# A change to a kernel

A Trainium2 kernel in raw Bass. Each change is traced through the code before it is run; then its result is given, and at the end why.

## The inputs

From the reference program:

~~~python
kernel_name = 'mk_xattn_seq_d1_seqx_r4_dbc7b7'
~~~

The reference program's inputs, by name, type and shape:

~~~text
x: float32 [16, 128, 320]
ctx_2048: float32 [16, 128, 512]
L0_xattn_to_q_w: float32 [320, 320]
L0_xattn_to_k_w: float32 [512, 320]
L0_xattn_to_v_w: float32 [512, 320]
L0_xattn_to_k_object_w: float32 [512, 320]
L0_xattn_to_v_object_w: float32 [512, 320]
L0_xattn_to_k_others_w: float32 [512, 320]
L0_xattn_to_v_others_w: float32 [512, 320]
L0_xattn_to_k_ip_w: float32 [512, 320]
L0_xattn_to_v_ip_w: float32 [512, 320]
L0_xattn_to_out_w: float32 [320, 320]
L0_xattn_to_out_b: float32 [320]
~~~

## The kernel

This version passes the check below. Parts that the changes do not touch are left out, as marked.

~~~python
from contextlib import ExitStack
import numpy as np
import concourse.bass as bass
from concourse import mybir
F32 = mybir.dt.float32
F32R = mybir.dt.float32r
BF16 = mybir.dt.bfloat16
ALU = mybir.AluOpType
ACT = mybir.ActivationFunctionType
AX_X = mybir.AxisListType.X
B, S, C, CA = 16, 128, 320, 512
H, HD = 20, 16
G = 4
N_TXT, N_OBJ, N_OTH = 77, 4, 4
N_IP = S - N_TXT - N_OBJ - N_OTH
N_BIG = N_TXT + N_IP
N_SML = N_OBJ
PAIRS = B // 2
T2 = 2 * S
SCALE = 1.0 / float(np.sqrt(HD))
KC = CA // 128
XC = [128, 128, C - 256]
HT = 4
NT = H // HT
SLOTS_Q = [0, 0, 0, 1, 1, 2]
SLOTS_K = [0, 1, 2, 0, 1, 0]
KS = 16 * len(SLOTS_Q)
HH = H // 2
MS = 3 * G
MR = MS * HH
OW = (G + 1) * HD
RELAY = 12 * 16
N_VDMA = 4 * 16
class Pair:
    def __init__(self, index, parity, use):
        self.i, self.par, self.use = index, parity, use
def pair(i):
    return Pair(i, i % 2, i // 2)
def build(nc, xT, xn, cM, cS, wq, wkt, wvt, wki, wvi, wko, wvo, wkh, wvh, wo, bo, ident_d, krow_d, ind_d, out):
    ctx = ExitStack()
    with ctx:
        def sb(name, shape, dt=F32):
            return ctx.enter_context(nc.sbuf_tensor(name, shape, dt))
        def ps(name, shape):
            return ctx.enter_context(nc.psum_tensor(name, shape, F32))
        def sem(name):
            return ctx.enter_context(nc.semaphore(name))
# ... lines 48 to 69 left out
        xb = cS_then_xb[:, :].rearrange("p (b n) -> p b n", b=2)
        qp = sb("qp", [128, 3, 3, T2], BF16)
        kp = sb("kp", [128, 3, 3, 2, S], BF16)
        ksm = sb("ksm", [128, 3, 3, B, 2 * N_SML], BF16)
        qr = sb("qr", [128, 3, T2])
        kr = sb("kr", [128, 3, 2, N_BIG])
        qst = [sb(f"qst{p}", [KS + MS, H, T2], BF16) for p in range(2)]
        kst = [sb(f"kst{p}", [KS + MS, H, T2], BF16) for p in range(2)]
        vbd = sb("vbd", [128, 2, 2, G + 1, C])
        vip = sb("vip", [2 * N_IP, C])
        vsm_then_os = sb("vsm_then_os", [128, 2 * C])
        vsm = vsm_then_os[0:B * N_SML, :].rearrange("p (g n) -> p g n", g=2)
        vs_dram = nc.dram_tensor("vs_dram", (PAIRS, 2, 2 * N_SML, C), F32, kind="Internal").ap()
# ... lines 83 to 85 left out
        mT = sb("mT", [MR, 2, 128], BF16)
        pT = wks_then_pT[:, :].rearrange("p (t j s) -> p t j s", t=NT, j=HT)
        rz = sb("rz", [128, 2, HT, G])
        og = wvs_then_og[:, :].rearrange("p (b h g d) -> p b h g d", b=2, h=H, g=G)
        os = vsm_then_os[:, :].rearrange("p (h y d) -> p h y d", h=H, y=2)
# ... lines 91 to 94 left out
        res = sb("res", [128, 2, C])
        ps_s = [ps(f"ps_s{k}", [128, HT, S]) for k in range(2)]
        ps_t = [ps(f"ps_t{k}", [128, HT, S]) for k in range(2)]
        ps_o = [ps(f"ps_o{k}", [128, 512]) for k in range(2)]
        ps_p = [ps(f"ps_p{k}", [128, 512]) for k in range(2)]
# ... lines 100 to 106 left out
        q_done, k_done, v_done = sem("q_done"), sem("k_done"), sem("v_done")
        q_hi, k_hi, q_rest, k_rest = sem("q_hi"), sem("k_hi"), sem("q_rest"), sem("k_rest")
        q_mid, k_mid, k_small = sem("q_mid"), sem("k_mid"), sem("k_small")
        q_parts, k_parts = sem("q_parts"), sem("k_parts")
        q_st = [sem(f"q_st{p}") for p in range(2)]
        k_st = [sem(f"k_st{p}") for p in range(2)]
        v_put, vip_out = sem("v_put"), sem("vip_out")
        v_in = [sem(f"v_in{p}") for p in range(2)]
# ... lines 115 to 124 left out
        @block.sync
        def _(sp):
            xn_v = xn.rearrange("(p b q) n -> p b q n", b=2, q=S)
            out_v = out.rearrange("(p b q) n -> p b q n", b=2, q=S)
            def addresses(i, *tensors):
                if not isinstance(i, int):
                    for t in tensors:
                        sp.snap(i * (t.size() // t.shape[0]) * 4)
            def load_x_turned(i, p):
                sp.dma_start(xT_sb[:, p, 0:2, :], xT[i, 0:256, :].rearrange("(k p) t -> p k t", p=128)).then_inc(x_in[p], 16)
                sp.dma_start(xT_sb[0:XC[2], p, 2, :], xT[i, 256:C, :]).then_inc(x_in[p], 16)
            def load_tokens(i, p):
                load_x_turned(i, p)
                sp.dma_start(cT_sb[:, p, :, :], cM[i].rearrange("(k p) t -> p k t", p=128)).then_inc(c_in[p], 16)
            def load_next(q):
                addresses(q.i, xT, cM)
                sp.wait_ge(v_done, 3 * (q.i - 1))
                load_tokens(q.i, q.par)
            def stack(q, parts, slots, to, parts_done, done):
                for c in range(2):
                    sp.wait_ge(parts_done, 2 * q.i + 1 + c)
                    for n, part in enumerate(slots):
                        rows = slice(16 * n, 16 * n + 16)
                        if c == 0:
                            sp.dma_start(to[q.par][rows, 0:16, :], parts[:, part, 0:2, :]).then_inc(done[q.par], 16)
                        else:
                            sp.dma_start(to[q.par][rows, 16:H, :], parts[0:XC[2], part, 2, :]).then_inc(done[q.par], 16)
            kp_v = kp[:, :, :, :, :].rearrange("p a c b t -> p a c (b t)")
            def stack_q(q):
                stack(q, qp, SLOTS_Q, qst, q_parts, q_st)
            def stack_k(q):
                sp.wait_ge(k_small, 2 * q.i + 1)
                stack(q, kp_v, SLOTS_K, kst, k_parts, k_st)
            def spread_v(q):
                for g in range(2):
                    k0 = N_BIG + g * N_SML
                    sp.dma_start(vbd[k0:k0 + N_SML, q.par, :, 2 + g, :],
                                 vs_dram[q.i, :, g * N_SML:(g + 1) * N_SML, :].rearrange("b t n -> t b n"))\
                      .then_inc(v_in[q.par], 16)
                sp.wait_ge(vip_out, q.i + 1)
                for b in range(2):
                    sp.dma_start(vbd[N_TXT:N_BIG, q.par, b, 1, :], vip[b * N_IP:(b + 1) * N_IP, :])\
                      .then_inc(v_in[q.par], 16)
            def load_x(a, b):
                sp.dma_start(xn_sb[:, b, :], xn_v[a, b]).then_inc(xn_in[b], 16)
            def store(a, b):
                sp.wait_ge(res_done, 2 * a + b + 1)
                sp.dma_start(out_v[a, b], res[:, b, :]).then_inc(stored[b], 16)
            def step(q, a, first=False):
                if a is not None:
                    if not first:
                        sp.wait_ge(xb_done, 2 * a - 1)
                    load_x(a, 0)
                if q is not None:
                    stack_k(q)
                    stack_q(q)
                if a is not None:
                    if not first:
                        store(a - 1, 1)
                        sp.wait_ge(xb_done, 2 * a)
                    load_x(a, 1)
                if q is not None:
                    if not (isinstance(q.i, int) and q.i < 2):
                        sp.wait_ge(pv_done, 2 * NT * (q.i - 1))
                    spread_v(q)
                if a is not None:
                    store(a, 0)
            sp.dma_start(cS_sb[:, :, :], cS.rearrange("(k p) t -> p k t", p=128)).then_inc(w_ks, 16)
            for g, wk in enumerate((wko, wkh)):
                sp.dma_start(wks_sb[:, g, :, :], wk.rearrange("(k p) n -> p k n", p=128)).then_inc(w_ks, 16)
            sp.dma_start(cT_sb[:, 0, :, :], cM[0].rearrange("(k p) t -> p k t", p=128)).then_inc(c_in[0], 16)
            for g, wk in enumerate((wkt, wki)):
                sp.dma_start(wk_sb[g][:, :, :], wk.rearrange("(k p) n -> p k n", p=128)).then_inc(w_k, 16)
            sp.dma_start(wq_sb[:, 0:2, :], wq[0:256, :].rearrange("(k p) n -> p k n", p=128)).then_inc(w_q, 16)
            sp.dma_start(wq_sb[0:XC[2], 2, :], wq[256:C, :]).then_inc(w_q, 16)
            load_x_turned(0, 0)
            for g, wv in enumerate((wvo, wvh)):
                sp.dma_start(wvs_sb[:, g, :, :], wv.rearrange("(k p) n -> p k n", p=128)).then_inc(w_vs, 16)
            for g, wv in enumerate((wvt, wvi)):
                sp.dma_start(wv_sb[g][:, :, :], wv.rearrange("(k p) n -> p k n", p=128)).then_inc(w_v, 16)
            sp.dma_start(ident[:, :], ident_d).then_inc(consts, 16)
# ... lines 206 to 211 left out
            sp.dma_start(wo_sb[:, 0:2, :], wo[0:256, :].rearrange("(k p) n -> p k n", p=128)).then_inc(w_o, 16)
            sp.dma_start(wo_sb[0:XC[2], 2, :], wo[256:C, :]).then_inc(w_o, 16)
            sp.wait_ge(casts, 3)
            for p in range(2):
                sp.dma_start(kst[p][KS:KS + MS, :, :], krow[:, :].rearrange("r (o t) -> r o t", o=1)
                             .to_broadcast([MS, H, T2])).then_inc(krow_in, 16)
            stack_k(pair(0))
# ... lines 219 to 226 left out
            load_next(pair(2))
            step(pair(1), 0, first=True)
            load_next(pair(3))
            step(pair(2), 1)
# ... lines 231 to 241 left out
        def _(pe):
            def passes(q, plain, halves, m):
                if isinstance(q.i, int) and q.i == 0:
                    return [plain]
                (s, t) = halves
                return [(s[0], t[0]), (s[0], t[1]), (s[1], t[0])]
            def q_chunk(q, to, c):
                w, pairs = XC[c], passes(q, (wq_sb, xT_sb[:, q.par, :, :]), (wq_h, [x[:, :, :] for x in xT_h]), None)
                n = 0
                for wt, xt in pairs:
                    for k in range(3):
                        mm = nc.tensor.matmul(to, wt[0:XC[k], k, c * 128:c * 128 + w], xt[0:XC[k], k, :],
                                              start=(n == 0), stop=(n == 3 * len(pairs) - 1))
                        n += 1
                return mm
            def project_q01(q):
                pe.wait_ge(k_rest, 2 * q.i + 1)
                if isinstance(q.i, int) and q.i == 0:
                    pe.wait_ge(w_q, 32)
                    pe.wait_ge(x_in[0], 32)
                else:
                    pe.wait_ge(x_lo, 2 * q.i)
                for c in range(2):
                    mm = q_chunk(q, ps_p[0][:, c * T2:(c + 1) * T2], c)
                mm.then_inc(q_done, 1)
            def project_q2(q):
                pe.wait_ge(k_rest, 2 * q.i + 2)
                q_chunk(q, ps_p[1][0:XC[2], 0:T2], 2).then_inc(q_done, 1)
            def k_chunk(q, bank, at, c):
                w = XC[c]
                view = ps_p[bank][0:w, at:at + T2].rearrange("p (b t) -> p b t", b=2)
                for g, (t0, n) in enumerate(((0, N_TXT), (N_TXT, N_IP))):
                    rhs = cT_sb[:, q.par, :, 2 * t0:2 * (t0 + n)].rearrange("p k (b t) -> p k b t", b=2)
                    for k in range(KC):
                        mm = nc.tensor.matmul(view[:, :, t0:t0 + n], wk_sb[g][:, k, c * 128:c * 128 + w],
                                              rhs[:, k, :, :], start=(k == 0), stop=(k == KC - 1))
                return mm
            def project_k01(q):
                pe.wait_ge(c_in[q.par], 16 * (q.use + 1))
                if not (isinstance(q.i, int) and q.i == 0):
                    pe.wait_ge(vip_out, q.i)
                k_chunk(q, 0, 0, 0)
                k_chunk(q, 0, T2, 1).then_inc(k_done, 1)
            def project_k2(q):
                if not (isinstance(q.i, int) and q.i == 0):
                    pe.wait_ge(v_put, 2 * q.i)
                k_chunk(q, 1, 0, 2).then_inc(k_done, 1)
            def project_v(q, n):
                if n < 2:
                    pe.wait_ge(q_rest, 2 * q.i + 1 + n)
                else:
                    pe.wait_ge(v_put, 2 * q.i + 1)
                if n == 0 and not (isinstance(q.i, int) and q.i == 0):
# ... lines 295 to 303 left out
                mm.then_inc(v_done, 1)
            def score_tile(a, b, t, fresh):
                n = 2 * a.i + b
                if t >= 2:
# ... lines 308 to 318 left out
            def turn_maxima(a, b):
                n = 2 * a.i + b
                pe.wait_ge(m_parts, n + 1)
                for half in range(2):
                    mm = nc.tensor.matmul(ps_s[1][0:MR, half, :], mp[:, half, :, :, :].rearrange("p a g h -> p (a g h)"),
                                          identb[:, :], start=True, stop=True)
                mm.then_inc(mt_done, 1)
            def exp_tile(a, b, t, fresh):
                n = 2 * a.i + b
                bank = t_bank(b, 1 + t)
# ... lines 329 to 341 left out
                mm.then_inc(t_done, 1)
            def value_tile(a, b, t, fresh):
                n = 2 * a.i + b
                bank = (n0(b) + t) % 2
# ... lines 346 to 356 left out
            def turn_heads(n, b):
                pe.wait_ge(t_exp, NT * n)
                pe.wait_ge(o_sum, n)
                flat = ps_t[t_bank(b, 0)][:, :, :].rearrange("p j t -> p (j t)")
                for c in range(3):
                    mm = nc.tensor.transpose(flat[0:XC[c], c * 128:(c + 1) * 128],
                                             on[:, 1 - b, c * 128:c * 128 + XC[c]], ident[:, :])
                mm.then_inc(ot_done, 1)
            def output(n, b, last=False):
                if not last:
                    pe.wait_ge(t_exp, NT * n + NT - 1)
                pe.wait_ge(ot_out, n)
                flat = ps_t[t_bank(b, NT + 1)][:, :, :].rearrange("p j t -> p (j t)")
                for c in range(3):
                    mm = nc.tensor.matmul(flat[:, 0:C], oT[0:XC[c], 1 - b, c, :], wo_sb[0:XC[c], c, :],
                                          start=(c == 0), stop=(c == 2))
                mm.then_inc(out_done, 1)
            def attend(a, b, fresh, nxt, nb):
                n = 2 * a.i + b
                if nxt is not None:
                    if nb == 0:
                        pe.wait_ge(q_st[nxt.par], RELAY * (nxt.use + 1))
                        pe.wait_ge(k_st[nxt.par], RELAY * (nxt.use + 1))
                    score_tile(nxt, nb, 0, False)
                    score_tile(nxt, nb, 1, False)
                for t in range(NT):
                    value_tile(a, b, t, fresh)
                    if t + 2 < NT:
                        exp_tile(a, b, t + 2, fresh)
                        if nxt is not None:
                            score_tile(nxt, nb, t + 2, False)
                if not fresh:
                    output(n, b)
                if nxt is not None:
                    turn_maxima(nxt, nb)
            def step(q, a, first=False):
                if q is not None:
                    project_k01(q)
                    project_k2(q)
                if not first:
                    turn_heads(2 * a.i, 0)
                exp_tile(a, 0, 0, first)
                if q is not None:
                    project_q01(q)
                exp_tile(a, 0, 1, first)
                if q is not None:
                    project_q2(q)
                attend(a, 0, first, a, 1)
                if q is not None:
                    project_v(q, 0)
                    project_v(q, 1)
                turn_heads(2 * a.i + 1, 1)
                if q is not None:
                    project_v(q, 2)
                for t in range(2):
                    exp_tile(a, 1, t, False)
                attend(a, 1, False, q, 0)
            pe.wait_ge(w_ks, 48)
            pe.wait_ge(casts, 1)
            small_k = ps_s[0][:, :, :].rearrange("p j t -> p (j t)")
            for g in range(2):
                for c in range(3):
                    w = XC[c]
                    view = small_k[0:w, c * 128:(c + 1) * 128].rearrange("p (b r) -> p b r", b=B)
                    rhs = cS_sb[:, :, g * B * N_SML:(g + 1) * B * N_SML].rearrange("p k (b t) -> p k b t", b=B)
# ... lines 422 to 441 left out
            pe.wait_ge(sm_vout, 2)
            pe.wait_ge(q_st[0], RELAY)
            pe.wait_ge(k_st[0], RELAY)
            for t in range(NT):
                score_tile(pair(0), 0, t, True)
# ... lines 447 to 452 left out
            pe.wait_ge(w_o, 32)
            step(pair(1), pair(0), first=True)
            with pe.Fori(0, (PAIRS - 2) // 2) as j:
                step(Pair(2 + 2 * j, 0, 1 + j), Pair(1 + 2 * j, 1, j))
# ... lines 457 to 461 left out
        def _(act):
            def q_high(q, c):
                act.wait_ge(q_done, 2 * q.i + 1 + c)
                if c == 0:
                    if not (isinstance(q.i, int) and q.i == 0):
                        act.wait_ge(q_st[1 - q.par], RELAY * (q.use + q.par))
                    nc.scalar.activation(qp[:, 0, 0:2, :].rearrange("p c t -> p (c t)"), ps_p[0][:, :],
                                         ACT.Copy).then_inc(q_hi, 1)
                else:
                    nc.scalar.activation(qp[0:XC[2], 0, 2, :], ps_p[1][0:XC[2], 0:T2], ACT.Copy).then_inc(q_hi, 1)
            def k_high(q, c):
                act.wait_ge(k_done, 2 * q.i + 1 + c)
                if c == 0:
                    if not (isinstance(q.i, int) and q.i == 0):
                        act.wait_ge(k_st[1 - q.par], RELAY * (q.use + q.par))
                    src = ps_p[0][:, :].rearrange("p (m t) -> p m t", t=S)
                    dst = kp[:, 0, 0:2, :, :].rearrange("p c b t -> p (c b) t")
                    nc.scalar.activation(dst[:, :, 0:N_BIG], src[:, :, 0:N_BIG], ACT.Copy).then_inc(k_hi, 1)
                    small = ksm[:, :, :, :, :].rearrange("p a c (i b) r -> p i (a c) b r", b=2)
                    nc.scalar.activation(kp[:, :, :, :, N_BIG:S].rearrange("p a c b r -> p (a c) b r"),
                                         small[:, q.i, :, :, :], ACT.Copy).then_inc(k_small, 2)
                else:
                    src = ps_p[1][0:XC[2], 0:T2].rearrange("p (m t) -> p m t", t=S)
                    nc.scalar.activation(kp[0:XC[2], 0, 2, :, 0:N_BIG], src[:, :, 0:N_BIG], ACT.Copy).then_inc(k_hi, 1)
            def q_middle(q, c):
                act.wait_ge(q_rest, 2 * q.i + 1 + c)
                rows, cs = (128, slice(0, 2)) if c == 0 else (XC[2], slice(2, 3))
                nc.scalar.activation(qp[0:rows, 1, cs, :], qr[0:rows, cs, :], ACT.Copy).then_inc(q_mid, 1)
            def k_middle(q, c):
                act.wait_ge(k_rest, 2 * q.i + 1 + c)
                rows, cs = (128, slice(0, 2)) if c == 0 else (XC[2], slice(2, 3))
                nc.scalar.activation(kp[0:rows, 1, cs, :, 0:N_BIG].rearrange("p c b t -> p (c b) t"),
                                     kr[0:rows, cs, :, :].rearrange("p c b t -> p (c b) t"), ACT.Copy).then_inc(k_mid, 1)
            def v_text(q, b):
                act.wait_ge(v_done, 3 * q.i + 1 + b)
                nc.scalar.activation(vbd[0:N_TXT, q.par, b, 0, :], ps_p[b][0:N_TXT, 0:C], ACT.Copy).then_inc(v_put, 1)
            def v_image(q):
                act.wait_ge(v_done, 3 * q.i + 3)
                if not (isinstance(q.i, int) and q.i == 0):
                    act.wait_ge(v_in[1 - q.par], N_VDMA * (q.use + q.par))
                nc.scalar.activation(vip[:, :], ps_p[0][0:2 * N_IP, 0:C], ACT.Copy).then_inc(vip_out, 1)
            def heads_out(n, b):
                act.wait_ge(ot_done, n)
                flat = ps_t[t_bank(b, 0)][:, :, :].rearrange("p j t -> p (j t)")
                dst = oT[:, 1 - b, :, :].rearrange("p c t -> p (c t)")
                nc.scalar.activation(dst[:, 0:256], flat[:, 0:256], ACT.Copy)
                nc.scalar.activation(dst[0:XC[2], 256:384], flat[0:XC[2], 256:384], ACT.Copy).then_inc(ot_out, 1)
            def maxima_out(a, b):
                n = 2 * a.i + b
                act.wait_ge(mt_done, n + 1)
                if not (first_pair(a) and b == 0):
                    act.wait_ge(m_st, 16 * n)
                nc.scalar.activation(mT[:, :, :], ps_s[1][0:MR, 0:2, :], ACT.Copy).then_inc(mt_out, 1)
                act.wait_ge(mt_out, n + 1)
                act.dma_start(qst[a.par][KS:KS + MS, :, b * S:(b + 1) * S],
                              mT[:, :, :].rearrange("p f q -> p (f q)")).then_inc(m_st, 16)
            def exponentials(a, b, t, fresh):
                n = 2 * a.i + b
                bank = t_bank(b, 1 + t)
                act.wait_ge(t_done, NT * n + t + 1)
                if not fresh:
                    act.wait_ge(pv_done, NT * (n - 1) + t + 1)
                nc.scalar.activation(pT[:, t, :, :], ps_t[bank][:, :, :], ACT.Exp, scale=SCALE)\
                  .then_inc(t_exp, 1)
            def high_halves(q):
                act.wait_ge(x_in[q.par], 32 * (q.use + 1))
                act.wait_ge(q_done, 2 * q.i)
                nc.scalar.activation(xT_h[0][:, 0:2, :], xT_sb[:, q.par, 0:2, :], ACT.Copy).then_inc(x_hi, 1)
                nc.scalar.activation(xT_h[0][0:XC[2], 2, :], xT_sb[0:XC[2], q.par, 2, :], ACT.Copy).then_inc(x_hi, 1)
            def high_context(q):
                act.wait_ge(c_in[q.par], 16 * (q.use + 1))
                act.wait_ge(v_done, 3 * q.i)
                nc.scalar.activation(cT_h[0][:, :, :], cT_sb[:, q.par, :, :], ACT.Copy).then_inc(c_hi, 1)
            def attend(a, b, fresh, nxt, nb):
                for t in range(2, NT):
                    exponentials(a, b, t, fresh)
                if nxt is not None:
                    maxima_out(nxt, nb)
            def step(q, a, first=False):
                if q is not None:
                    high_halves(q)
                    high_context(q)
                    k_high(q, 0)
                    k_middle(q, 0)
                    k_high(q, 1)
                if not first:
                    heads_out(2 * a.i, 0)
                if q is not None:
                    k_middle(q, 1)
                exponentials(a, 0, 0, first)
                if q is not None:
                    q_high(q, 0)
                exponentials(a, 0, 1, first)
                if q is not None:
                    q_middle(q, 0)
                    q_high(q, 1)
                    q_middle(q, 1)
                attend(a, 0, first, a, 1)
                if q is not None:
                    v_text(q, 0)
                    v_text(q, 1)
                heads_out(2 * a.i + 1, 1)
                exponentials(a, 1, 0, False)
                if q is not None:
                    v_image(q)
                exponentials(a, 1, 1, False)
                attend(a, 1, False, q, 0)
            act.wait_ge(sm_k, 1)
            small_k = ps_s[0][:, :, :].rearrange("p j t -> p (j t)")
            nc.scalar.activation(ksm[:, 0, :, :, :].rearrange("p c b r -> p (c b r)"), small_k[:, 0:384],
                                 ACT.Copy).then_inc(sm_hi, 1)
            act.wait_ge(sm_parts, 1)
            k_high(pair(0), 0)
            k_middle(pair(0), 0)
            k_high(pair(0), 1)
            k_middle(pair(0), 1)
            q_high(pair(0), 0)
            q_middle(pair(0), 0)
            q_high(pair(0), 1)
            q_middle(pair(0), 1)
            for g in range(2):
                act.wait_ge(sm_v, g + 1)
# ... lines 584 to 589 left out
            nc.scalar.activation(wq_h[0][:, 0:2, :], wq_sb[:, 0:2, :], ACT.Copy).then_inc(w_hi, 1)
            nc.scalar.activation(wq_h[0][0:XC[2], 2, :], wq_sb[0:XC[2], 2, :], ACT.Copy).then_inc(w_hi, 1)
            for g in range(2):
                nc.scalar.activation(wv_h[g][0][:, :, :], wv_sb[g][:, :, :], ACT.Copy).then_inc(w_hi, 1)
            step(pair(1), pair(0), first=True)
            with act.Fori(0, (PAIRS - 2) // 2) as j:
                step(Pair(2 + 2 * j, 0, 1 + j), Pair(1 + 2 * j, 1, j))
# ... lines 597 to 600 left out
        def _(dve):
            def q_low(q, c):
                dve.wait_ge(q_hi, 2 * q.i + 1 + c)
                if not (isinstance(q.i, int) and q.i == 0):
                    dve.wait_ge(q_parts, 2 * q.i)
                if c == 0:
                    nc.vector.tensor_tensor(qr[:, 0:2, :].rearrange("p c t -> p (c t)"), ps_p[0][:, :],
                                            qp[:, 0, 0:2, :].rearrange("p c t -> p (c t)"), ALU.subtract).then_inc(q_rest, 1)
                else:
                    nc.vector.tensor_tensor(qr[0:XC[2], 2, :], ps_p[1][0:XC[2], 0:T2], qp[0:XC[2], 0, 2, :],
                                            ALU.subtract).then_inc(q_rest, 1)
            def k_low(q, c):
                dve.wait_ge(k_hi, 2 * q.i + 1 + c)
                if not (isinstance(q.i, int) and q.i == 0):
                    dve.wait_ge(k_parts, 2 * q.i)
                if c == 0:
                    src = ps_p[0][:, :].rearrange("p (m t) -> p m t", t=S)
                    hi = kp[:, 0, 0:2, :, :].rearrange("p c b t -> p (c b) t")
                    dst = kr[:, 0:2, :, :].rearrange("p c b t -> p (c b) t")
                    nc.vector.tensor_tensor(dst, src[:, :, 0:N_BIG], hi[:, :, 0:N_BIG], ALU.subtract).then_inc(k_rest, 1)
                else:
                    src = ps_p[1][0:XC[2], 0:T2].rearrange("p (m t) -> p m t", t=S)
                    nc.vector.tensor_tensor(kr[0:XC[2], 2, :, :], src[:, :, 0:N_BIG], kp[0:XC[2], 0, 2, :, 0:N_BIG],
                                            ALU.subtract).then_inc(k_rest, 1)
            def maxima(a, b, t, fresh):
                n = 2 * a.i + b
                dve.wait_ge(s_done, NT * n + t + 1)
                if t == 0 and not fresh:
                    dve.wait_ge(m_parts, n)
                src, hs = ps_s[t % 2], slice(t * HT, (t + 1) * HT)
                nc.vector.tensor_reduce(nm[:, hs, 0:1], src[:, :, 0:N_TXT], AX_X, ALU.max, negate=True)
                nc.vector.tensor_reduce(nm[:, hs, 1:2], src[:, :, N_TXT:N_BIG], AX_X, ALU.max, negate=True)
                nc.vector.tensor_reduce(nm[:, hs, 2:4], src[:, :, N_BIG:S].rearrange("p j (g t) -> p j g t", g=2),
                                        AX_X, ALU.max, negate=True).then_inc(s_max, 1)
            def split_maxima(a, b, link):
                n = 2 * a.i + b
                nm_v = nm[:, :, :].rearrange("p (h f) g -> p f g h", f=2)
                if link == 0:
                    dve.wait_ge(s_max, NT * (n + 1))
                    nc.vector.tensor_copy(mp[:, :, 0, :, :], nm_v).then_inc(m_chain, 1)
                elif link == 1:
                    dve.wait_ge(m_chain, 3 * n + 1)
                    nc.vector.tensor_tensor(nmr[:, :, :, :], nm_v, mp[:, :, 0, :, :], ALU.subtract).then_inc(m_chain, 1)
                elif link == 2:
                    dve.wait_ge(m_chain, 3 * n + 2)
                    nc.vector.tensor_copy(mp[:, :, 1, :, :], nmr[:, :, :, :]).then_inc(m_chain, 1)
                else:
                    dve.wait_ge(m_chain, 3 * n + 3)
                    nc.vector.tensor_tensor(mp[:, :, 2, :, :], nmr[:, :, :, :], mp[:, :, 1, :, :], ALU.subtract).then_inc(m_parts, 1)
            def heads_of(bank):
                return ps_o[bank][:, 0:HT * OW].rearrange("p (j w) -> p j w", w=OW)
            def invert(a, b, t):
                n = 2 * a.i + b
                bank = (n0(b) + t) % 2
                dve.wait_ge(pv_done, NT * n + t + 1)
                nc.vector.reciprocal(rz[:, bank, :, :], heads_of(bank)[:, :, G * HD:G * HD + G]).then_inc(z_inv, 1)
            def normalise(a, b, t, fresh):
                n = 2 * a.i + b
                bank = (n0(b) + t) % 2
                if t == 0 and not fresh and not (first_pair(a) and b == 1):
                    dve.wait_ge(o_sum, n - 1)
                dve.wait_ge(z_inv, NT * n + t + 1)
                nc.vector.tensor_tensor(og[:, b, t * HT:(t + 1) * HT, :, :].rearrange("p j g d -> p (j g) d"),
                                        heads_of(bank)[:, :, 0:G * HD].rearrange("p j (g d) -> p j g d", g=G),
                                        rz[:, bank, :, :].rearrange("p j (g o) -> p j g o", o=1).to_broadcast([128, HT, G, HD]),
                                        ALU.mult).then_inc(o_norm, 1)
            def result(n, b):
                dve.wait_ge(out_done, n)
                dve.wait_ge(xb_done, n)
                flat = ps_t[t_bank(b, NT + 1)][:, :, :].rearrange("p j t -> p (j t)")
                nc.vector.tensor_tensor(res[:, 1 - b, :], flat[:, 0:C], xb[:, 1 - b, :], ALU.add).then_inc(res_done, 1)
            def attend(a, b, fresh, nxt, nb):
                if nxt is not None:
                    maxima(nxt, nb, 0, False)
                for t in range(NT):
                    ahead = nxt is not None and t + 1 < NT
                    if ahead:
                        maxima(nxt, nb, t + 1, False)
                    tail = nxt is not None and t >= NT - 2
                    if tail:
                        split_maxima(nxt, nb, 2 * (t - NT + 2))
                    invert(a, b, t)
                    if tail:
                        split_maxima(nxt, nb, 2 * (t - NT + 2) + 1)
                    normalise(a, b, t, fresh)
                if not fresh:
                    if b == 1 and not first_pair(a):
                        dve.wait_ge(stored[0], 16 * a.i)
                    if b == 0 and not second_pair(a):
                        dve.wait_ge(stored[1], 16 * (a.i - 1))
                    result(2 * a.i + b, b)
            def step(q, a, first=False):
                if q is not None:
                    for c in range(2):
                        k_low(q, c)
                    for c in range(2):
                        q_low(q, c)
                attend(a, 0, first, a, 1)
                attend(a, 1, False, q, 0)
            small_k = ps_s[0][:, :, :].rearrange("p j t -> p (j t)")
            nc.vector.memset(small_k, 0.0).then_inc(casts, 1)
            dve.wait_ge(sm_hi, 1)
            nc.vector.tensor_tensor(ksr.rearrange("p c b r -> p (c b r)"), small_k[:, 0:384],
                                    ksm[:, 0, :, :, :].rearrange("p c b r -> p (c b r)"), ALU.subtract).then_inc(sm_rest, 1)
            for c in range(2):
                k_low(pair(0), c)
            for c in range(2):
                q_low(pair(0), c)
            dve.wait_ge(consts, 48)
            nc.vector.tensor_copy(identb[:, :], ident[:, :]).then_inc(casts, 1)
            nc.vector.tensor_copy(krow[:, :], krow_f[:, :]).then_inc(casts, 1)
            for t in range(NT):
                maxima(pair(0), 0, t, True)
            for link in range(4):
                split_maxima(pair(0), 0, link)
            dve.wait_ge(w_hi, 4)
            nc.vector.tensor_tensor(wq_h[1][:, 0:2, :], wq_sb[:, 0:2, :], wq_h[0][:, 0:2, :].bitcast(F32),
                                    ALU.subtract).then_inc(w_lo, 1)
            nc.vector.tensor_tensor(wq_h[1][0:XC[2], 2, :], wq_sb[0:XC[2], 2, :], wq_h[0][0:XC[2], 2, :].bitcast(F32),
                                    ALU.subtract).then_inc(w_lo, 1)
            for g in range(2):
                nc.vector.tensor_tensor(wv_h[g][1][:, :, :], wv_sb[g][:, :, :], wv_h[g][0][:, :, :].bitcast(F32),
                                        ALU.subtract).then_inc(w_lo, 1)
            step(pair(1), pair(0), first=True)
            step(pair(2), pair(1))
            step(pair(3), pair(2))
            with dve.Fori(0, (PAIRS - 4) // 2) as j:
                step(Pair(4 + 2 * j, 0, 2 + j), Pair(3 + 2 * j, 1, 1 + j))
                step(Pair(5 + 2 * j, 1, 2 + j), Pair(4 + 2 * j, 0, 2 + j))
            step(None, pair(PAIRS - 1))
            dve.wait_ge(stored[1], 16 * (PAIRS - 1))
            result(B, 0)
        @block.gpsimd
        def _(pool):
            def sum_groups(n, b):
                pool.wait_ge(o_norm, NT * (n + 1))
                g_v = og[:, b, :, :, :].rearrange("p h (x y) d -> p h x (y d)", x=2)
                s_v = os[:, :, :, :].rearrange("p h y d -> p h (y d)")
                nc.gpsimd.tensor_tensor(s_v, g_v[:, :, 0, :], g_v[:, :, 1, :], ALU.add).then_inc(o_half, 1)
                pool.wait_ge(o_half, n + 1)
                nc.gpsimd.tensor_tensor(on[:, b, :].rearrange("p (h d) -> p h d", d=HD), os[:, :, 0, :], os[:, :, 1, :],
                                        ALU.add).then_inc(o_sum, 1)
            def add_bias(a, b):
                pool.wait_ge(xn_in[b], 16 * (a + 1))
                nc.gpsimd.tensor_tensor(xb[:, b, :], xn_sb[:, b, :], bias[:, :], ALU.add).then_inc(xb_done, 1)
            def q_split(q):
                for c in range(2):
                    rows, cs = (128, slice(0, 2)) if c == 0 else (XC[2], slice(2, 3))
                    pool.wait_ge(q_mid, 2 * q.i + 1 + c)
                    nc.gpsimd.tensor_tensor(qp[0:rows, 2, cs, :], qr[0:rows, cs, :], qp[0:rows, 1, cs, :],
                                            ALU.subtract).then_inc(q_parts, 1)
            def k_split(q):
                for c in range(2):
                    rows, cs = (128, slice(0, 2)) if c == 0 else (XC[2], slice(2, 3))
                    def view(x):
                        return x.rearrange("p c b t -> p (c b) t")
                    rest = view(kr[0:rows, cs, :, :])
                    mid = view(kp[0:rows, 1, cs, :, 0:N_BIG])
                    pool.wait_ge(k_mid, 2 * q.i + 1 + c)
                    nc.gpsimd.tensor_tensor(view(kp[0:rows, 2, cs, :, 0:N_BIG]), rest, mid, ALU.subtract).then_inc(k_parts, 1)
            def low_halves(q):
                for c in range(2):
                    rows, cs = (128, slice(0, 2)) if c == 0 else (XC[2], slice(2, 3))
                    pool.wait_ge(x_hi, 2 * q.i - 1 + c)
                    nc.gpsimd.tensor_tensor(xT_h[1][0:rows, cs, :], xT_sb[0:rows, q.par, cs, :],
                                            xT_h[0][0:rows, cs, :].bitcast(F32), ALU.subtract).then_inc(x_lo, 1)
            def low_context(q):
                pool.wait_ge(c_hi, q.i)
                nc.gpsimd.tensor_tensor(cT_h[1][:, :, :], cT_sb[:, q.par, :, :], cT_h[0][:, :, :].bitcast(F32),
                                        ALU.subtract).then_inc(c_lo, 1)
            def finish(a, b):
                n = 2 * a.i + b - 1
                if not (first_pair(a) or (second_pair(a) and b == 0)):
                    pool.wait_ge(ot_done, n - 1)
                    pool.wait_ge(res_done, n - 1)
                sum_groups(n, 1 - b)
                add_bias(a.i - (1 - b), 1 - b)
            def step(q, a, first=False):
                if not first:
                    finish(a, 0)
                if q is not None:
                    low_halves(q)
                    k_split(q)
                    low_context(q)
                    q_split(q)
                finish(a, 1)
            nc.gpsimd.memset(vbd[:, :, :, 0:G, :].rearrange("p q b g n -> p (q b) (g n)"), 0.0).then_inc(zeros, 1)
            pool.wait_ge(sm_rest, 1)
            nc.gpsimd.tensor_copy(ksm[:, 1, :, :, :], ksr).then_inc(sm_mid, 1)
            pool.wait_ge(sm_mid, 1)
            nc.gpsimd.tensor_tensor(ksm[:, 2, :, :, :], ksr, ksm[:, 1, :, :, :], ALU.subtract).then_inc(sm_parts, 1)
            k_split(pair(0))
            q_split(pair(0))
            pool.wait_ge(consts, 48)
            pool.wait_ge(sm_dram, 32)
            step(pair(1), pair(0), first=True)
            step(pair(2), pair(1))
            step(pair(3), pair(2))
            with pool.Fori(0, (PAIRS - 4) // 2) as j:
                step(Pair(4 + 2 * j, 0, 2 + j), Pair(3 + 2 * j, 1, 1 + j))
                step(Pair(5 + 2 * j, 1, 2 + j), Pair(4 + 2 * j, 0, 2 + j))
            step(None, pair(PAIRS - 1))
            pool.wait_ge(ot_done, B - 2)
            sum_groups(B - 1, 1)
            pool.wait_ge(res_done, B - 2)
            add_bias(PAIRS - 1, 1)
def t_bank(b, position):
    return (b * (NT + 2) + position) % 2
def n0(b):
    return b * NT
def first_pair(a):
    return isinstance(a.i, int) and a.i == 0
def second_pair(a):
    return isinstance(a.i, int) and a.i == 1
def kernel(**inputs):
# ... lines 816 to 847 left out
    for name, a in arrays.items():
        args.append(nc.dram_tensor("in_" + name, a.shape, F32, kind="ExternalInput").ap())
    out = nc.dram_tensor("out_0", (B * S, C), F32, kind="ExternalOutput").ap()
# ... lines 851 to 854 left out
~~~

## The check

Each version is built for the chip and then run in the instruction-level simulator with its race detector on. The run must end, and the outputs must be finite and agree with the reference within bounds. A version can fail by a data race, a semaphore race, a deadlock, NaN or inf, wrong values, a read of memory that it has not written, or a refusal by the build. The simulator fills memory that was never written with NaN and refuses most reads of bytes that still belong to an earlier tile.

## Change 1, to the kernel above

~~~diff
--- before.py
+++ after.py
@@ -140,21 +140,22 @@
                 addresses(q.i, xT, cM)
                 sp.wait_ge(v_done, 3 * (q.i - 1))
                 load_tokens(q.i, q.par)
-            def stack(q, parts, slots, to, parts_done, done):
+            def stack(q, parts, slots, to, part_done, done):
                 for c in range(2):
-                    sp.wait_ge(parts_done, 2 * q.i + 1 + c)
-                    for n, part in enumerate(slots):
-                        rows = slice(16 * n, 16 * n + 16)
-                        if c == 0:
-                            sp.dma_start(to[q.par][rows, 0:16, :], parts[:, part, 0:2, :]).then_inc(done[q.par], 16)
-                        else:
-                            sp.dma_start(to[q.par][rows, 16:H, :], parts[0:XC[2], part, 2, :]).then_inc(done[q.par], 16)
+                    for part in range(3):
+                        sp.wait_ge(part_done[part], 2 * q.i + 1 + c)
+                        for n in [n for n in range(len(slots)) if slots[n] == part]:
+                            rows = slice(16 * n, 16 * n + 16)
+                            if c == 0:
+                                sp.dma_start(to[q.par][rows, 0:16, :], parts[:, part, 0:2, :]).then_inc(done[q.par], 16)
+                            else:
+                                sp.dma_start(to[q.par][rows, 16:H, :], parts[0:XC[2], part, 2, :]).then_inc(done[q.par], 16)
             kp_v = kp[:, :, :, :, :].rearrange("p a c b t -> p a c (b t)")
             def stack_q(q):
-                stack(q, qp, SLOTS_Q, qst, q_parts, q_st)
+                stack(q, qp, SLOTS_Q, qst, (q_hi, q_mid, q_parts), q_st)
             def stack_k(q):
                 sp.wait_ge(k_small, 2 * q.i + 1)
-                stack(q, kp_v, SLOTS_K, kst, k_parts, k_st)
+                stack(q, kp_v, SLOTS_K, kst, (k_hi, k_mid, k_parts), k_st)
             def spread_v(q):
                 for g in range(2):
                     k0 = N_BIG + g * N_SML
@@ -532,9 +533,11 @@
                 act.wait_ge(c_in[q.par], 16 * (q.use + 1))
                 act.wait_ge(v_done, 3 * q.i)
                 nc.scalar.activation(cT_h[0][:, :, :], cT_sb[:, q.par, :, :], ACT.Copy).then_inc(c_hi, 1)
-            def attend(a, b, fresh, nxt, nb):
+            def attend(a, b, fresh, nxt, nb, middle=None):
                 for t in range(2, NT):
                     exponentials(a, b, t, fresh)
+                if middle is not None:
+                    q_middle(middle, 1)
                 if nxt is not None:
                     maxima_out(nxt, nb)
             def step(q, a, first=False):
@@ -555,8 +558,7 @@
                 if q is not None:
                     q_middle(q, 0)
                     q_high(q, 1)
-                    q_middle(q, 1)
-                attend(a, 0, first, a, 1)
+                attend(a, 0, first, a, 1, q)
                 if q is not None:
                     v_text(q, 0)
                     v_text(q, 1)
@@ -630,6 +632,8 @@
                 src, hs = ps_s[t % 2], slice(t * HT, (t + 1) * HT)
                 nc.vector.tensor_reduce(nm[:, hs, 0:1], src[:, :, 0:N_TXT], AX_X, ALU.max, negate=True)
                 nc.vector.tensor_reduce(nm[:, hs, 1:2], src[:, :, N_TXT:N_BIG], AX_X, ALU.max, negate=True)
+            def maxima_small(t):
+                src, hs = ps_s[t % 2], slice(t * HT, (t + 1) * HT)
                 nc.vector.tensor_reduce(nm[:, hs, 2:4], src[:, :, N_BIG:S].rearrange("p j (g t) -> p j g t", g=2),
                                         AX_X, ALU.max, negate=True).then_inc(s_max, 1)
             def split_maxima(a, b, link):
@@ -669,20 +673,25 @@
                 dve.wait_ge(xb_done, n)
                 flat = ps_t[t_bank(b, NT + 1)][:, :, :].rearrange("p j t -> p (j t)")
                 nc.vector.tensor_tensor(res[:, 1 - b, :], flat[:, 0:C], xb[:, 1 - b, :], ALU.add).then_inc(res_done, 1)
-            def attend(a, b, fresh, nxt, nb):
+            def attend(a, b, fresh, nxt, nb, low=None):
                 if nxt is not None:
                     maxima(nxt, nb, 0, False)
+                    maxima_small(0)
                 for t in range(NT):
                     ahead = nxt is not None and t + 1 < NT
                     if ahead:
                         maxima(nxt, nb, t + 1, False)
                     tail = nxt is not None and t >= NT - 2
+                    invert(a, b, t)
+                    if ahead:
+                        maxima_small(t + 1)
                     if tail:
                         split_maxima(nxt, nb, 2 * (t - NT + 2))
-                    invert(a, b, t)
+                    normalise(a, b, t, fresh)
                     if tail:
                         split_maxima(nxt, nb, 2 * (t - NT + 2) + 1)
-                    normalise(a, b, t, fresh)
+                if low is not None:
+                    q_low(low, 1)
                 if not fresh:
                     if b == 1 and not first_pair(a):
                         dve.wait_ge(stored[0], 16 * a.i)
@@ -693,9 +702,8 @@
                 if q is not None:
                     for c in range(2):
                         k_low(q, c)
-                    for c in range(2):
-                        q_low(q, c)
-                attend(a, 0, first, a, 1)
+                    q_low(q, 0)
+                attend(a, 0, first, a, 1, q)
                 attend(a, 1, False, q, 0)
             small_k = ps_s[0][:, :, :].rearrange("p j t -> p (j t)")
             nc.vector.memset(small_k, 0.0).then_inc(casts, 1)
@@ -711,6 +719,7 @@
             nc.vector.tensor_copy(krow[:, :], krow_f[:, :]).then_inc(casts, 1)
             for t in range(NT):
                 maxima(pair(0), 0, t, True)
+                maxima_small(t)
             for link in range(4):
                 split_maxima(pair(0), 0, link)
             dve.wait_ge(w_hi, 4)
@@ -743,12 +752,11 @@
             def add_bias(a, b):
                 pool.wait_ge(xn_in[b], 16 * (a + 1))
                 nc.gpsimd.tensor_tensor(xb[:, b, :], xn_sb[:, b, :], bias[:, :], ALU.add).then_inc(xb_done, 1)
-            def q_split(q):
-                for c in range(2):
-                    rows, cs = (128, slice(0, 2)) if c == 0 else (XC[2], slice(2, 3))
-                    pool.wait_ge(q_mid, 2 * q.i + 1 + c)
-                    nc.gpsimd.tensor_tensor(qp[0:rows, 2, cs, :], qr[0:rows, cs, :], qp[0:rows, 1, cs, :],
-                                            ALU.subtract).then_inc(q_parts, 1)
+            def q_split(q, c):
+                rows, cs = (128, slice(0, 2)) if c == 0 else (XC[2], slice(2, 3))
+                pool.wait_ge(q_mid, 2 * q.i + 1 + c)
+                nc.gpsimd.tensor_tensor(qp[0:rows, 2, cs, :], qr[0:rows, cs, :], qp[0:rows, 1, cs, :],
+                                        ALU.subtract).then_inc(q_parts, 1)
             def k_split(q):
                 for c in range(2):
                     rows, cs = (128, slice(0, 2)) if c == 0 else (XC[2], slice(2, 3))
@@ -768,12 +776,14 @@
                 pool.wait_ge(c_hi, q.i)
                 nc.gpsimd.tensor_tensor(cT_h[1][:, :, :], cT_sb[:, q.par, :, :], cT_h[0][:, :, :].bitcast(F32),
                                         ALU.subtract).then_inc(c_lo, 1)
-            def finish(a, b):
+            def finish(a, b, q=None):
                 n = 2 * a.i + b - 1
                 if not (first_pair(a) or (second_pair(a) and b == 0)):
                     pool.wait_ge(ot_done, n - 1)
                     pool.wait_ge(res_done, n - 1)
                 sum_groups(n, 1 - b)
+                if q is not None:
+                    q_split(q, 1)
                 add_bias(a.i - (1 - b), 1 - b)
             def step(q, a, first=False):
                 if not first:
@@ -782,15 +792,16 @@
                     low_halves(q)
                     k_split(q)
                     low_context(q)
-                    q_split(q)
-                finish(a, 1)
+                    q_split(q, 0)
+                finish(a, 1, q)
             nc.gpsimd.memset(vbd[:, :, :, 0:G, :].rearrange("p q b g n -> p (q b) (g n)"), 0.0).then_inc(zeros, 1)
             pool.wait_ge(sm_rest, 1)
             nc.gpsimd.tensor_copy(ksm[:, 1, :, :, :], ksr).then_inc(sm_mid, 1)
             pool.wait_ge(sm_mid, 1)
             nc.gpsimd.tensor_tensor(ksm[:, 2, :, :, :], ksr, ksm[:, 1, :, :, :], ALU.subtract).then_inc(sm_parts, 1)
             k_split(pair(0))
-            q_split(pair(0))
+            for c in range(2):
+                q_split(pair(0), c)
             pool.wait_ge(consts, 48)
             pool.wait_ge(sm_dram, 32)
             step(pair(1), pair(0), first=True)
~~~

### Trace

1. The diff, hunk by hunk.
 - Sync `stack`: one wait on `parts_done` becomes three, on (`q_hi`, `q_mid`, `q_parts`) or (`k_hi`, `k_mid`, `k_parts`). The DMAs into `qst`/`kst` are grouped by part.
 - ACT `attend`/`step`: `q_middle(q, 1)` moves behind the exponentials of (a,0), ahead of `maxima_out`.
 - DVE `maxima`: the third reduce, with the `s_max` increment, becomes `maxima_small(t)`.
 - DVE `attend`/`step`: order becomes invert, `maxima_small`, split link, normalise, split link. `q_low(q, 1)` moves behind the tile loop of (a,0). The prologue gains `maxima_small(t)`.
 - Pool: `q_split` takes one chunk. Chunk 1 moves into `finish(a, 1, q)`, between `sum_groups` and `add_bias`. The prologue loops over c.

2. DMA count in `stack`. `SLOTS_Q` gives part 0 slots 0,1,2, part 1 slots 3,4, part 2 slot 5. `SLOTS_K` gives 0,3,5; 1,4; 2. That is 6 DMAs per chunk, 12 per pair, 12*16 = 192 = `RELAY`. Rows and shapes are unchanged, so the full-count waits still mean all twelve.

3. Are the source bytes ready for each part? `q_hi` and `q_mid` rise by one per chunk, c=0 then c=1, on ACT alone; the value 2i+1+c names exactly that chunk of pair i. For pair 0 the waits are 1 and 2, for pair 7 15 and 16. For k, columns `N_BIG:S` of every part come from the activation that does `then_inc(k_small, 2)`, and `sp.wait_ge(k_small, 2 * q.i + 1)` still heads `stack_k`. Each part therefore has its writer's own semaphore.

4. Can the earlier start overwrite `qst[par]` while PE still reads pair i-2? `q_hi` for pair i follows `q_done` of `project_q01(i)`, in PE `step(i, i-1)`. The last score and exp tiles of pair i-2 belong to PE `step(i-1, i-2)`, ahead of that. The Trainium skill (TensorE page) states that matmuls start and complete in program order, so `q_done` covers them. For `kst` the chain is `k_done`, then `k_hi`. The maxima rows `KS:KS+MS` are separate. This holds.

5. Can ACT or Pool overwrite `qp`/`kp` while an earlier relay DMA reads them? `q_high(q, 0)` waits for `q_st[1 - q.par]` at `RELAY * (q.use + q.par)`: for pair 1, 192*(0+1) on `q_st[0]`; for pair 2, 192*(1+0) on `q_st[1]`. All of the previous pair's relay is counted. `q_middle` follows on ACT and `q_split` follows `q_mid`. While part 0 is being relayed, ACT writes part 1 or chunk 2, which are other bytes.

6. The split `maxima`. `maxima_small(t)` has no `s_done` wait, but the matching `maxima(..., t)` waited on the same queue before it. Every call has its partner: tile 0 before the loop, tiles 1 to 4 under `ahead`, and the prologue. So `s_max` still gains 5 per half. The increment sits on the last of three in-order reduces; VectorE is strict FIFO. Link 0 runs at t=3, after `maxima_small(4)`, and waits `s_max` at `NT * (n + 1)`.

7. Does delaying `s_max` past `invert` lock PE and DVE? The waits inside `score_tile` and `value_tile` are partly left out; the natural need is that score t waits for the maxima of t-2, and value t for the normalise of t-2. PE runs score 0, score 1, value 0, score 2, value 1, score 3, value 2, score 4, value 3, value 4.
 DVE runs max 0 with small 0, max 1, invert 0 (value 0), small 1, normalise 0; max 2 (score 2, freed by small 0), invert 1, small 2; max 3 (score 3, freed by small 1), invert 2, small 3; max 4 (score 4, freed by small 2), invert 3, small 4. Each wait points to something already issued on the other queue, so no cycle appears.

8. The split links. At t=3 links 0 and 1 run, at t=4 links 2 and 3, with the same `m_chain` values 3n+1, 3n+2, 3n+3. `turn_maxima` waits `m_parts` at n+1; on PE it follows all value tiles, so link 3 behind the last invert and normalise is reachable. `rz[:, bank]` is rewritten by invert t after normalise t-2 on the same queue, as the old order had it, and `normalise` keeps its `z_inv` wait.

9. `q_low(q, 1)` late. It waits `q_hi` 2i+2, which ACT gives before its `attend`, after `project_q2`. It waits `q_parts` 2i, the previous pair's two splits. `ps_p[1]` stays held meanwhile: `project_v(q, 1)` waits `q_rest` 2i+2, so PE cannot write the bank early. PE reaches that wait only after `attend(a, 0)`, and the DVE loop ahead of `q_low` needs nothing later from PE.

10. ACT `q_middle(q, 1)` now stands before `maxima_out(a, 1)`. Could DVE need that `maxima_out` before `q_low(q, 1)`? The DVE loop takes `s_done`, `pv_done`, `z_inv`, `o_sum` and DVE's own `s_max` and `m_chain`, none of which needs that `maxima_out`. The exponentials that feed the value tiles come before it on ACT. So it is released.

11. Pool `finish(a, 1, q)`. Its waits `ot_done` and `res_done` are 2a-1, met in the previous step; `sum_groups(2a, 0)` needs `o_norm` 5(2a+1), from the DVE loop of (a,0). Then `q_split(q, 1)` needs `q_mid` 2i+2 from step 10. For pair 1: `first_pair` skips the first waits, `o_norm` 5, `q_mid` 4. `add_bias` follows and lifts `xb_done` to 2a+1; `result(2a, 0)`, which DVE runs next, needs only 2a, already given in `finish(a, 0)`. No loop there.

12. Sync now stays in `stack_q(q)` until that split. Does anything on the way need a later sync instruction? `add_bias(a, 0)` needs `load_x(a, 0)`, issued before the stacks. `add_bias(a-1, 1)` needs `load_x(a-1, 1)` from the previous sync step. `result(2a, 0)` needs `stored[1]` at 16(a-1), from `store(a-2, 1)`, also previous. Value tiles of pair a need its `spread_v`, previous too. The store behind `stack_q` waits `res_done` 2a, reachable. PE's wait for `q_st` in `attend(a, 1)` follows all of these sources.

13. The next trip and the end. DVE `q_low(q+1, 0)` waits `q_parts` 2(i+1), given by Pool after `sum_groups(2a, 0)`, before overwriting `qr`. At the last step q is None: `low`, `middle` and the Pool `q` are None, and chunk calls vanish on all engines together.

14. Forecast: the riskiest change is the long chain DVE `q_low(q, 1)`, ACT `q_middle`, Pool `q_split`, sync `stack_q`, PE; it closes because `q_low` stands before `result` and needs only the previous pair's `q_parts`. The earlier relay into `qst` closes through `q_done`. The remaining doubt lies in the left-out tile waits. A pass is expected.

Verdict before the run: it passes the check (chance of passing: 87 in 100).

### Result

The version passed the check.

## Why change 1 passed

A near version deadlocked:

~~~text
DeadlockException: Deadlock detected!
simulate(): machine quiescent with 31 timeline(s) still parked — deadlock:
  core 0 I-166: parked on SemWait { wait: SyncWait { sync_type: semaphore, id: 130, ant_name: Some("q_mid"), wait_mode: sem_ge_imm, wait_value: Some(4), wait_reg: None }, receive_overhead_ns: 0 }
  core 0 I-1877: parked on SemWait { wait: SyncWait { sync_type: semaphore, id: 128, ant_name: Some("q_rest"), wait_mode: sem_ge_imm, wait_value: Some(4), wait_reg: None }, receive_overhead_ns: 8 }
[cut]
~~~

From that version to this one:

~~~diff
--- before.py
+++ after.py
@@ -683,12 +683,12 @@
                         maxima(nxt, nb, t + 1, False)
                     tail = nxt is not None and t >= NT - 2
-                    if tail:
-                        split_maxima(nxt, nb, 2 * (t - NT + 2))
                     invert(a, b, t)
                     if ahead:
                         maxima_small(t + 1)
                     if tail:
+                        split_maxima(nxt, nb, 2 * (t - NT + 2))
+                    normalise(a, b, t, fresh)
+                    if tail:
                         split_maxima(nxt, nb, 2 * (t - NT + 2) + 1)
-                    normalise(a, b, t, fresh)
                 if low is not None:
                     q_low(low, 1)
~~~

The easiest place to break is DVE `attend`. The change moves the `s_max` increment into `maxima_small(t)` and places `maxima_small(t + 1)` behind `invert(a, b, t)`. Link 0 of `split_maxima` runs at t=3 and waits `s_max` at `NT * (n + 1)`, so the fifth small reduce must come before it on the same queue. Here the order at t=3 is `invert`, `maxima_small(4)`, link 0, and the wait is met.

The near version put link 0 before `invert` and `maxima_small(t + 1)`. In the first step `nxt` is pair 0 with b=1, so n=1 and link 0 asks for 10. The prologue gave 5 and `maxima_small(0)` to `maxima_small(3)` gave 4, making 9. The tenth increment stands behind the wait on the same queue, so DVE stops.

DVE then never reaches `q_low(low, 1)`, and `q_rest` never gets pair 1's second count, 4. The park on `q_rest` 4 is likely ACT's `q_middle(middle, 1)`. Without it `q_mid` stays below 4, where sync's `stack` parks. Pool does not reach `q_split(q, 1)`: it stops ahead of it in `sum_groups`, which waits for `o_norm` 5 and gets 3. The message does not name the queues. Both printed waits are consequences; the link 0 wait is not among the uncut lines. The rule, that an engine's own wait cannot be met by its later instruction, rests on the queue running in order, as step 6 says of VectorE.

The trace in hindsight. Step 6 decided it: it places link 0 at t=3 after `maxima_small(4)`, with five increments per half, exactly the order the near version lacked. Step 8 correctly carries the link order through t=4. Steps 9 to 12 traced the `q_low`, `q_middle`, `q_split`, `stack_q` chain, and the pass settles that it drains in the simulator. Step 7 rested on left-out waits in `score_tile` and `value_tile`, named there as the natural need; step 4 also places `qst` reads in tiles partly left out. The pass settles these doubts for the simulated run; the chip was not run.

To carry over. When a semaphore increment is moved later on an engine's queue, check that each wait on the same queue needing that count still stands behind the last required increment, counting at the loop trip where the wait first appears.
